# A change to a kernel

A Trainium2 kernel in Tile for eight cores. Each change is traced through the code before it is run; then its result is given, and at the end why.

## The inputs

From the reference program:

~~~python
kernel_name = 'mk_xattn_ffn_d1_seqx_r2_340537'
~~~

The reference program's inputs, by name, type and shape, before any split over the cores:

~~~text
x: bfloat16 [8, 512, 2048]
ctx_4096: bfloat16 [8, 512, 2048]
L0_ffn_W: bfloat16 [2048, 2048]
L0_ffn_bias: bfloat16 [2048]
L0_ffn_A: bfloat16 [16, 16, 2048]
L0_ffn_Bf: bfloat16 [16, 2048, 16]
L0_ffn_coeffs: bfloat16 [16]
L0_ffn_scales: bfloat16 [16]
~~~

## The kernel

This version passes the check below.

~~~python
import numpy as np
import concourse.bass as bass
import concourse.tile as tile
from concourse import mybir
from concourse.libnrt import (
    PhysicalAddress,
    get_dma_mask_from_physical,
    logical_to_physical_core_id,
)
BF = mybir.dt.bfloat16
FH = mybir.dt.float16
F32 = mybir.dt.float32
OP = mybir.AluOpType
ACT = mybir.ActivationFunctionType
ENG = mybir.EngineType
GROUPS = [list(range(8))]
P = 128
CORES = ("core_a", "core_b", "hbm")
def input_shard_spec():
    return {
        "x": (CORES, None, None),
        "ctx_4096": (CORES, None, None),
        "L0_ffn_W": (CORES, None),
        "L0_ffn_Bf": (None, CORES, None),
    }
def _bases():
    s = 1 / np.sqrt(512.0)
    ks = np.concatenate([[256], np.arange(1, 256)])[None, :]
    cyc, odd = 2 * np.pi * ks / 512, 2 * np.pi * (2 * np.arange(256)[None, :] + 1) / 1024
    j = np.arange(256)[:, None]
    h = np.where(j == 0, 0.5, 1.0)
    FC, FS, NC, NS = (s * f(w * (j - 255.5)) for w in (cyc, odd) for f in (np.cos, np.sin))
    KC, KS, KN, KM = (s * f(w * j) * h for w in (cyc, odd) for f in (np.cos, np.sin))
    FC[:, 0] = 0
    KS[:, 0] = 0
    dc = np.zeros((256, 128))
    dc[:, 0] = h[:, 0] / 1024
    last = np.zeros((128, 128))
    last[0, 0] = 0.5
    wr = np.where(ks.T == 256, 1.0, 2.0)
    t = np.arange(256)[None, :] + 0.5
    IC, IS = wr * np.cos(cyc.T * t), -wr * np.sin(cyc.T * t)
    IC[0] = 0
    HC, HS = np.cos(odd.T * t), -np.sin(odd.T * t)
    fold = lambda m: m.reshape(2, 128, -1).transpose(1, 0, 2).reshape(128, -1)
    fwd = np.concatenate([fold(m) for m in (FC, FS, KC, KS, dc)] + [last] + [fold(m) for m in (KN, KM, NC, NS)], 1)
    inv = np.concatenate([fold(m) for m in (IC, IS, IC / 2, IS / 2, HC, HS)], 1)
    eye = np.eye(128)
    eyes = np.concatenate([eye, eye, eye, -eye], 1)
    return (a.astype(np.float16) for a in (fwd, inv, eyes))
def kernel(tc, ins, outs):
    nc = tc.nc
    x, ctx = ins["x"], ins["ctx_4096"]
    W, A, Bf = ins["L0_ffn_W"], ins["L0_ffn_A"], ins["L0_ffn_Bf"]
    out = outs[0]
    fwd_np, inv_np, eyes_np = _bases()
    fwd_d = nc.inline_tensor(fwd_np, name="fwd_basis")
    inv_d = nc.inline_tensor(inv_np, name="inv_basis")
    eyes_d = nc.inline_tensor(eyes_np, name="eyes")
    NFW = fwd_np.shape[1]
    flip_d = nc.dram_tensor("flip", [256, 2048], FH)
    land = nc.dram_tensor("land", [3, 7, P * 1024], BF)
    from contextlib import ExitStack
    with ExitStack() as es:
        pool = lambda name, bufs=1, **k: es.enter_context(tc.sbuf_pool(name=name, bufs=bufs, **k))
        const = pool("const")
        keep = pool("keep")
        small = pool("small", 4)
        mids = ExitStack()
        mpool = lambda name, bufs: mids.enter_context(tc.sbuf_pool(name=name, bufs=bufs))
        mid, dbl, tri, quad = mpool("mid", 1), mpool("dbl", 2), mpool("tri", 3), mpool("quad", 4)
        ps = es.enter_context(tc.psum_pool(name="ps", bufs=2))
        xt = keep.tile([P, 4, 2048], BF, name="xt")
        x2 = xt[:].bitcast(FH)
        wall = keep.tile([P, 8, 16, 256], FH, name="wall")
        wmine = keep.tile([P, 16, 256], FH, name="wmine")
        fwd = const.tile([P, NFW], FH, name="fwd")
        inv = const.tile([P, 6, 2, 256], FH, name="inv")
        eyes = const.tile([P, 512], FH, name="eyes")
        vl = const.tile([P, 2048], BF, name="vl")
        eyeb = const.tile([P, P], BF, name="eyeb")
        bt = const.tile([P, 2, 256], FH, name="bt")
        eps = const.tile([P, 1], F32, name="eps")
        junk = const.tile([P, 1], F32, name="junk")
        avg = const.tile([P, P], FH, name="avg")
        xi = const.tile([P, 2], mybir.dt.int32, name="xi")
        ki = const.tile([P, 2, 4], mybir.dt.int32, name="ki")
        ones = const.tile([1, P], FH, name="ones")
        yi = const.tile([P, 2], mybir.dt.int32, name="yi")
        mv1 = const.tile([P, 4, 2], F32, name="mv1")
        rs1 = const.tile([P, 4], F32, name="rs1")
        wa = wall[:, 0:2].rearrange("p a j o -> p (a j o)").bitcast(BF).rearrange("p (i d) -> p i d", i=4)
        mrow = wall[:, 3, 0, :]
        jk = wall[:, 2, 0:8].rearrange("p j o -> p (j o)")
        tt, ts = nc.vector.tensor_tensor, nc.vector.tensor_scalar
        at = bass.IndirectOffsetOnAxis
        order, first_order = ExitStack(), ExitStack()
        order.enter_context(tc.manual_schedule(engines={ENG.PE, ENG.Activation, ENG.DVE}))
        first_order.enter_context(tc.manual_schedule(engines={ENG.Pool, ENG.SP}))
        nc.vector.memset(eps[:], 1e-5)
        nc.vector.memset(avg[:], -1 / 2048.0)
        nc.vector.memset(ones[:], 1.0)
        nc.scalar.activation(junk[:], eps[:], ACT.Sqrt)
        nc.gpsimd.iota(xi[:], pattern=[[-P, 2]], base=511, channel_multiplier=-1)
        for j in range(2):
            nc.sync.dma_start(out=xt[:, j, :], in_=x[0, j * P : (j + 1) * P, :])
            last_x = nc.gpsimd.indirect_dma_start(out=xt[:, 2 + j, :], out_offset=None, in_=x[0], in_offset=at(ap=xi[:, j : j + 1], axis=0))
        nc.gpsimd.iota(ki[:], pattern=[[-P * 4, 2], [1, 4]], base=1020, channel_multiplier=-4)
        nc.gpsimd.iota(yi[:], pattern=[[-P, 2]], base=255, channel_multiplier=-1)
        kts = []
        def load_ctx(c):
            kt = dbl.tile([P, 4, 512], BF, name="kt")
            first = nc.sync.dma_start(out=kt[:, 0:2, :], in_=ctx[0, 255:511, c * 512 : (c + 1) * 512].rearrange("(j p) f -> p j f", p=P))
            for j in range(2):
                nc.gpsimd.indirect_dma_start(
                    out=kt[:, 2 + j, :],
                    out_offset=None,
                    in_=ctx[0].rearrange("r (c f) -> (r c) f", c=4),
                    in_offset=at(ap=ki[:, j, c : c + 1], axis=0),
                )
            nc.sync.dma_start(out=vl[:, c * 512 : (c + 1) * 512], in_=ctx[0, 511, c * 512 : (c + 1) * 512].partition_broadcast(P))
            kts.append(kt)
            return first
        load_ctx(0)
        nc.gpsimd.dma_start(out=fwd[:, 0:2432], in_=fwd_d[:, 0:2432])
        nc.gpsimd.dma_start(out=inv[:, 0:2], in_=inv_d[:, 0:1024].rearrange("p (m t f) -> p m t f", m=2, t=2))
        tc.add_manual_dep(
            load_ctx(1).ins,
            last_x.ins.name,
            mybir.DependencyInfo(mybir.DependencyClass.Sync, mybir.DependencyReason.DATA),
            reason="x first",
        )
        nc.gpsimd.dma_start(out=fwd[:, 2432:NFW], in_=fwd_d[:, 2432:NFW])
        bfl = wall[:, 3, 2:4, :].bitcast(BF)
        cw = small.tile([P, 2, 2], BF, name="cw", bufs=1)
        wv = small.tile([P, 2], F32, name="wv", bufs=1)
        def load_weights():
            nc.sync.dma_start(out=eyes[:], in_=eyes_d[:, :])
            nc.sync.dma_start(out=wa[:, 0:2, :], in_=W[:, :].rearrange("(h p) d -> p h d", p=P))
            for h in range(2):
                nc.sync.dma_start(
                    out=bfl[:, h, :].rearrange("p (e r) -> p e r", e=16),
                    in_=Bf[:, h * P : (h + 1) * P, :].rearrange("e o r -> o e r"),
                )
                for i, nm in enumerate(("L0_ffn_coeffs", "L0_ffn_scales")):
                    src = ins[nm][h * 8 : (h + 1) * 8].unsqueeze(1).unsqueeze(2).to_broadcast([8, 16, 1])
                    nc.sync.dma_start(out=cw[:, h, i : i + 1], in_=src)
            nc.sync.dma_start(out=wa[:, 2:4, :], in_=A[:, :, :].rearrange("e r d -> (e r) d").rearrange("(h p) d -> p h d", p=P))
            nc.sync.dma_start(out=inv[:, 2:6], in_=inv_d[:, 1024:3072].rearrange("p (m t f) -> p m t f", m=4, t=2))
        FC, FS, KC, KS, KN, KM, NC, NS = range(8)
        fb = lambda m, t, f: fwd[:, m * 512 + (m >= 4) * 384 + t * 256 + f * P :][:, 0:P]
        IC, IS, GC, GS, HC, HS = range(6)
        vl2 = vl[:].bitcast(FH)
        def dft(dst, m, src, extra=(), tag="a"):
            if tag == "a":
                pt = ps.tile([P, 2, 512], F32, name="dftps", tag="a")
                out = [pt[:, 0, :], pt[:, 1, :]]
            else:
                out = [ps.tile([P, 512], F32, name="dftps1", tag=tag)[:] for _ in range(2)]
            for f in range(2):
                mms = [(fb(m, t, f), src[:, t, :]) for t in range(2)] + (list(extra) if f == 0 else [])
                for i, (a, b) in enumerate(mms):
                    nc.tensor.matmul(out[f], lhsT=a, rhs=b, start=(i == 0), stop=(i == len(mms) - 1))
                if tag != "a":
                    nc.scalar.copy(dst[:, f, :], out[f])
            if tag == "a":
                nc.scalar.copy(dst, pt[:])
        KF, K, QF, Q, S = ([None] * 4 for _ in range(5))
        def k_fold(c, eng, parts=range(3)):
            cs = slice(c * 512, (c + 1) * 512)
            kt = kts[c]
            if 0 in parts:
                KF[c] = dbl.tile([P, 2, 512], FH, name="ke"), kt[:, 0:2, :].bitcast(FH)
            ke, ko = KF[c]
            if 0 in parts:
                eng.tensor_tensor(out=ke[:], in0=kt[:, 0:2, :], in1=kt[:, 2:4, :], op=OP.add)
            if 1 in parts:
                eng.tensor_tensor(out=ko, in0=kt[:, 0:2, :], in1=kt[:, 2:4, :], op=OP.subtract)
            if 2 in parts:
                eng.tensor_tensor(out=ke[:], in0=ke[:], in1=vl2[:, cs].unsqueeze(1).to_broadcast([P, 2, 512]), op=OP.subtract)
        def k_cyc(c, parts=(0, 1)):
            ke, ko = KF[c]
            if 0 in parts:
                K[c] = tri.tile([P, 4, 512], FH, name="kc"), tri.tile([P, 4, 512], FH, name="ks")
                dft(K[c][0][:, 0:2], KC, ke)
            if 1 in parts:
                const_part = [(fwd[:, 2048 + t * P : 2176 + t * P], ke[:, t, :]) for t in range(2)]
                const_part.append((fwd[0:1, 2304:2432], vl2[0:1, c * 512 : (c + 1) * 512]))
                dft(K[c][1][:, 0:2], KS, ko, const_part)
        def k_odd(c):
            (ke, ko), (kc, ks) = KF[c], K[c]
            dft(kc[:, 2:4], KN, ke)
            dft(ks[:, 2:4], KM, ko)
        def q_fold(c, eng=nc.vector):
            cs = slice(c * 512, (c + 1) * 512)
            xn = dbl.tile([P, 4, 512], FH, name="xn")
            qe = dbl.tile([P, 2, 512], FH, name="qe")
            QF[c] = qe, xn[:, 0:2, :]
            for j in range(4):
                ts(out=xn[:, j, :], in0=xt[:, j, cs], scalar1=mv1[:, j, 0:1], scalar2=rs1[:, j : j + 1], op0=OP.subtract, op1=OP.mult)
            eng.tensor_tensor(out=qe[:], in0=xn[:, 0:2, :], in1=xn[:, 2:4, :], op=OP.add)
            eng.tensor_tensor(out=xn[:, 0:2, :], in0=xn[:, 0:2, :], in1=xn[:, 2:4, :], op=OP.subtract)
        def q_dft(c):
            qe, qo = QF[c]
            Q[c] = qc, qs = mid.tile([P, 2, 512], FH, name="qc"), mid.tile([P, 2, 512], FH, name="qs")
            dft(qc[:], FC, qe)
            dft(qs[:], FS, qo)
        def cross(c):
            (qc, qs), (kc, ks) = Q[c], K[c]
            S[c] = s = mid.tile([P, 2, 2, 512], FH, name="S")
            tt(out=s[:, 0], in0=qc[:], in1=kc[:, 0:2], op=OP.mult)
            tt(out=s[:, 1], in0=qc[:], in1=ks[:, 0:2], op=OP.mult)
            tt(out=qc[:], in0=qs[:], in1=ks[:, 0:2], op=OP.mult)
            tt(out=qs[:], in0=qs[:], in1=kc[:, 0:2], op=OP.mult)
            tt(out=s[:, 0], in0=s[:, 0], in1=qc[:], op=OP.add)
            tt(out=s[:, 1], in0=s[:, 1], in1=qs[:], op=OP.subtract)
        scs, eos = {}, {}
        def corr(c, ct):
            cp = ps.tile([P, 2, 256], F32, name="cp", tag="corr")
            for m in range(2):
                for f in range(2):
                    nc.tensor.matmul(cp[:, m, :], lhsT=S[c][:, m, f, ct * P : (ct + 1) * P], rhs=inv[:, IC + m, f, :], start=(f == 0), stop=(f == 1))
            eo = dbl.tile([P, 2, 256], F32, name="eo")
            nc.scalar.copy(eo[:], cp[:])
            eos[c, ct] = eo
        def corr_sum(c, ct):
            eo = eos[c, ct]
            sc = quad.tile([P, 2, 257], F32, name="sc")
            scs[c, ct] = sc
            flat = sc[:].rearrange("p a b -> p (a b)")
            pool_tt = nc.gpsimd.tensor_tensor
            pool_tt(out=flat[:, 1:256], in0=eo[:, 0, 0:255], in1=eo[:, 1, 0:255], op=OP.add)
            pool_tt(out=flat[:, 257:512], in0=eo[:, 0, 1:256], in1=eo[:, 1, 1:256], op=OP.subtract)
            pool_tt(out=flat[:, 512:513], in0=eo[:, 0, 255:256], in1=eo[:, 1, 255:256], op=OP.add)
            pool_tt(out=flat[:, 0:1], in0=eo[:, 0, 0:1], in1=eo[:, 1, 0:1], op=OP.subtract)
        wns = {}
        def top(c, cts):
            ws = []
            for ct in cts:
                m8, n8 = small.tile([P, 8], F32, name="m8"), small.tile([P, 8], F32, name="n8")
                nm = small.tile([P, 2], F32, name="nm")
                ex = quad.tile([P, 2, 256], FH, name="ex")
                rest = dbl.tile([P, 2, 256], F32, name="rest")
                wns[c, ct] = ex, nm
                ws.append((scs[c, ct][:, :, 0:256], m8, n8, nm, ex, rest))
            for cp, m8, n8, nm, ex, rest in ws:
                nc.vector.max(out=m8[:], in_=cp)
            for cp, m8, n8, nm, ex, rest in ws:
                ts(out=nm[:, 0:1], in0=m8[:, 0:1], scalar1=-1.0, scalar2=None, op0=OP.mult)
                nc.scalar.activation(ex[:], cp, ACT.Exp, bias=nm[:, 0:1], scale=1.0)
            for cp, m8, n8, nm, ex, rest in ws:
                nc.vector.match_replace(out=rest[:], in_to_replace=m8[:], in_values=cp, imm_value=-3.0e38)
            for cp, m8, n8, nm, ex, rest in ws:
                nc.vector.max(out=n8[:], in_=rest[:])
            for cp, m8, n8, nm, ex, rest in ws:
                nc.vector.scalar_tensor_tensor(out=ex[:], in0=cp, scalar=n8[:, 3:4], in1=ex[:], op0=OP.is_ge, op1=OP.mult, accum_out=nm[:, 1:2])
            for cp, m8, n8, nm, ex, rest in ws:
                nc.vector.reciprocal(nm[:, 1:2], nm[:, 1:2])
        def top_scale(c, ct):
            ex, nm = wns[c, ct]
            nc.scalar.mul(ex[:], ex[:], nm[:, 1:2])
        WF = [None] * 4
        def w_fold(c, ct):
            if ct == 0:
                WF[c] = mid.tile([P, 4, 512], FH, name="wf")
            wn = wns[c, ct][0]
            wp = ps.tile([P, 4, P], F32, name="wp", tag="corr")
            for t in range(2):
                o2 = wp[:, 2 * t : 2 * t + 2, :]
                for h in range(2):
                    nc.tensor.matmul(o2, lhsT=wn[:, h, t * P : (t + 1) * P], rhs=eyes[:, h * 256 : (h + 1) * 256], start=(h == 0), stop=(h == 1))
            nc.scalar.copy(WF[c][:, :, ct * P : (ct + 1) * P], wp[:])
        WS = [None] * 4
        def w_dft(c, parts=(0, 1)):
            wfr = WF[c][:].rearrange("p (t e) c -> p e t c", e=2)
            if 0 in parts:
                new = (lambda nm: mid.tile([P, 4, 512], FH, name=nm)) if c < 3 else (lambda nm: dbl.tile([P, 4, 512], FH, name="xn"))
                WS[c] = new("wc"), new("ws")
            wc, ws = WS[c]
            other = "a" if c < 3 else "conv"
            for i in parts:
                dft(wc[:, 2 * i : 2 * i + 2], (FC, NC)[i], wfr[:, 0])
                dft(ws[:, 2 * i : 2 * i + 2], (FS, NS)[i], wfr[:, 1], tag=other)
        PR = [None] * 4
        def conv_mul(c):
            (kc, ks), (wc, ws) = K[c], WS[c]
            pr = mid.tile([P, 4, 512], FH, name="pr")[:] if c < 3 else mid.tile([P, 2, 2, 512], FH, name="S")[:].rearrange("p a b f -> p (a b) f")
            PR[c] = pr, kc
            for h in (slice(0, 4),) if c < 3 else (slice(0, 2), slice(2, 4)):
                tt(out=pr[:, h], in0=kc[:, h], in1=wc[:, h], op=OP.mult)
                tt(out=kc[:, h], in0=kc[:, h], in1=ws[:, h], op=OP.mult)
                tt(out=wc[:, h], in0=ks[:, h], in1=wc[:, h], op=OP.mult)
                tt(out=ws[:, h], in0=ks[:, h], in1=ws[:, h], op=OP.mult)
                tt(out=kc[:, h], in0=kc[:, h], in1=wc[:, h], op=OP.subtract)
                tt(out=pr[:, h], in0=pr[:, h], in1=ws[:, h], op=OP.add)
        cvs, evs, uvs = {}, {}, {}
        def conv(c, i):
            t, o = divmod(i, 2)
            re, im = PR[c]
            cv = cvs[c, i] = ps.tile([P, 512], F32, name="cv", tag="conv")
            g, h = ((GC, re), (HS, im)) if o == 0 else ((HC, re), (GS, im))
            mms = [(inv[:, m, f, t * P : (t + 1) * P], src[:, f + (2 if m >= HC else 0), :]) for m, src in (g, h) for f in range(2)]
            if o == 0:
                mms.insert(0, (ones[:], K[c][1][0:1, 0, :]))
            for k, (a, b) in enumerate(mms):
                nc.tensor.matmul(cv[:], lhsT=a, rhs=b, start=(k == 0), stop=(k == len(mms) - 1))
        def conv_out(c, i, eng=None):
            t, o = divmod(i, 2)
            if o == 0:
                evs[c, t] = mid.tile([P, 2, 512], FH, name="ev")
            ev = evs[c, t]
            nc.scalar.copy(ev[:, o, :], cvs[c, i][:])
            if o == 1:
                eng = eng or nc.gpsimd
                uv = uvs[c, t] = mid.tile([P, 2, 512], FH, name="uv")
                eng.tensor_tensor(out=uv[:, 0, :], in0=ev[:, 0, :], in1=ev[:, 1, :], op=OP.add)
                eng.tensor_tensor(out=uv[:, 1, :], in0=ev[:, 0, :], in1=ev[:, 1, :], op=OP.subtract)
        def residual(c, t, eng):
            both = slice(t, t + 3, 2)
            cs = slice(c * 512, (c + 1) * 512)
            eng.tensor_tensor(out=x2[:, both, cs], in0=uvs[c, t][:], in1=xt[:, both, cs], op=OP.add)
        def w_small():
            tt(out=wv[:], in0=cw[:, :, 0], in1=cw[:, :, 1], op=OP.mult)
            for g in range(2):
                pt = ps.tile([P, 2, P], BF, name="pt", tag="conv")
                for h in range(2):
                    nc.tensor.transpose(pt[:, h, :], bfl[:, h, g * P : (g + 1) * P], eyeb[:])
                ts(out=bt[:, g, :].rearrange("p (h q) -> p h q", h=2), in0=pt[:], scalar1=wv[:, g : g + 1], scalar2=None, op0=OP.mult)
        def w_eff(j):
            pw = ps.tile([P, 2, 256], F32, name="pw", tag="conv")
            for k in range(2):
                ds = slice((j + k) * P, (j + k + 1) * P)
                for g in range(2):
                    nc.tensor.matmul(pw[:, k, :], lhsT=wa[:, 2 + g, ds], rhs=bt[:, g, :], start=(g == 0), stop=False)
                for h in range(2):
                    nc.tensor.matmul(pw[:, k, h * P : (h + 1) * P], lhsT=wa[:, h, ds], rhs=eyes[:, 0:P], start=False, stop=(h == 1))
            nc.scalar.copy(wmine[:, j : j + 2, :], pw[:])
        def w_centre():
            pm = ps.tile([P, 256], F32, name="pm", tag="conv")
            for j in range(16):
                nc.tensor.matmul(pm[:], lhsT=avg[:], rhs=wmine[:, j, :], start=(j == 0), stop=(j == 15))
            return lambda: nc.scalar.copy(mrow, pm[:])
        def w_subtract(j, eng):
            eng.tensor_tensor(out=wmine[:, j : j + 4, :], in0=wmine[:, j : j + 4, :], in1=mrow.unsqueeze(1).to_broadcast([P, 4, 256]), op=OP.add)
        gathers = ExitStack()
        def w_gather():
            cc = gathers.enter_context(tc.collective(replica_groups=GROUPS, shared_outs=[wall[:]], sems=1))
            inc = cc.remote_dma_broadcast_einops(
                wall[:].rearrange("p r j o -> p r (j o)"),
                wmine[:].rearrange("p j o -> p (j o)"),
                remote_sem=cc.sems[0],
                repeat="R p f -> S p R f",
            )
            return lambda: cc.wait_inc(cc.sems[0], inc, acquire=[wall[:]])
        xT = lambda l: wmine[:, (l % 2) * 8 : (l % 2) * 8 + 8, :].rearrange("p a (b q) -> p (a b) q", b=2)
        def transp(l, j0, n):
            tp = ps.tile([P, n, P], FH, name="tp", tag="corr")
            for j in range(n):
                nc.tensor.transpose(tp[:, j, :], x2[:, l, (j0 + j) * P : (j0 + j + 1) * P], eyes[:, 0:P])
            nc.scalar.copy(xT(l)[:, j0 : j0 + n, :], tp[:])
        def ffn(fp, l, o0, js, n=1024, first=0):
            w = min(n, 512)
            for o in range(first, n, 512):
                r = (o0 + o) // 256
                for j in js:
                    nc.tensor.matmul(
                        fp[:, o // 512, 0:w].rearrange("p (r o) -> p r o", o=256),
                        lhsT=xT(l)[:, j, :],
                        rhs=wall[:, r : r + w // 256, j, :],
                        start=(j == 0),
                        stop=(j == 15),
                    )
        double_last = lambda c: nc.scalar.mul(vl2[:, c * 512 : (c + 1) * 512], vl[:, c * 512 : (c + 1) * 512], 2.0)
        double_last(0)
        sm = small.tile([P, 2], F32, name="sm")
        nc.scalar.activation(jk, xt[:, 2, :], ACT.Square, accum_out=sm[:, 1:2])
        nc.scalar.activation(jk, xt[:, 2, :], ACT.Identity, accum_out=sm[:, 0:1])
        load_weights()
        for j in (0, 1, 3):
            st = small.tile([P, 4, 6], F32, name="st")
            for c in range(4):
                nc.vector.bn_stats(out=st[:, c, :], in_=xt[:, j, c * 512 : (c + 1) * 512])
            nc.vector.bn_aggr(out=mv1[:, j, :], in_=st[:])
        ts(out=sm[:], in0=sm[:], scalar1=1 / 2048.0, scalar2=None, op0=OP.mult)
        nc.vector.tensor_copy(mv1[:, 2, 0:1], sm[:, 0:1])
        tt(out=mv1[:, 2, 1:2], in0=sm[:, 0:1], in1=sm[:, 0:1], op=OP.mult)
        tt(out=mv1[:, 2, 1:2], in0=sm[:, 1:2], in1=mv1[:, 2, 1:2], op=OP.subtract)
        nc.scalar.activation(rs1[:], mv1[:, :, 1], ACT.Sqrt, bias=eps[:], scale=1.0)
        nc.scalar.activation(junk[:], rs1[:, 0:1], ACT.Exp, scale=0.0)
        k_fold(0, nc.vector)
        nc.vector.reciprocal(rs1[:], rs1[:])
        q_fold(0)
        warm = ps.tile([P, 512], F32, name="warm", tag="conv")
        for i in range(32):
            nc.tensor.matmul(warm[:], lhsT=avg[:], rhs=xt[:, i // 12, (i % 4) * 512 : (i % 4 + 1) * 512], start=True, stop=True)
        k_cyc(0)
        double_last(1)
        k_fold(1, nc.gpsimd)
        q_dft(0)
        q_fold(1)
        cross(0)
        k_odd(0)
        k_cyc(1)
        nc.vector.tensor_copy(eyeb[:], eyes[:, 0:P])
        w_small()
        corr(0, 0)
        corr_sum(0, 0)
        corr(0, 1)
        corr_sum(0, 1)
        load_ctx(2)
        q_dft(1)
        corr(0, 2)
        corr_sum(0, 2)
        corr(0, 3)
        corr_sum(0, 3)
        for c in range(3):
            if c > 0:
                corr_sum(c, 2)
                corr_sum(c, 3)
                top_scale(c - 1, 2)
                top_scale(c - 1, 3)
            top(c, (0, 1))
            if c == 0:
                k_odd(1)
                load_ctx(3)
                double_last(2)
                k_fold(2, nc.gpsimd)
            if c > 0:
                k_cyc(c + 1, [1])
                w_fold(c - 1, 2)
                w_fold(c - 1, 3)
                if c == 1:
                    mean_out()
                w_dft(c - 1)
                if c == 1:
                    for j in range(0, 16, 4):
                        w_subtract(j, nc.gpsimd)
                    gathered = w_gather()
                    double_last(3)
                    k_fold(3, nc.gpsimd)
            else:
                for j in range(0, 10, 2):
                    w_eff(j)
            top_scale(c, 0)
            top_scale(c, 1)
            if c > 0:
                w_fold(c, 0)
                w_fold(c, 1)
            else:
                for j in range(10, 16, 2):
                    w_eff(j)
            cross(c + 1)
            corr(c + 1, 0)
            corr(c + 1, 1)
            corr_sum(c + 1, 0)
            corr_sum(c + 1, 1)
            if c < 2:
                q_fold(c + 2)
            else:
                top(2, (2, 3))
            if c > 0:
                k_odd(c + 1)
                if c == 2:
                    corr(3, 2)
                    corr(3, 3)
                    corr_sum(3, 2)
                    corr_sum(3, 3)
                    top_scale(2, 2)
                    top_scale(2, 3)
                    w_fold(2, 2)
                    w_fold(2, 3)
                conv_mul(c - 1)
            else:
                w_fold(0, 0)
                w_fold(0, 1)
            if c > 0:
                conv(c - 1, 0)
                conv(c - 1, 1)
                conv_out(c - 1, 0)
                conv_out(c - 1, 1)
            if c < 2:
                top(c, (2, 3))
                q_dft(c + 2)
                corr(c + 1, 2)
                corr(c + 1, 3)
            if c > 0:
                residual(c - 1, 0, nc.gpsimd)
            if c > 0:
                conv(c - 1, 2)
                conv(c - 1, 3)
                conv_out(c - 1, 2)
                conv_out(c - 1, 3)
            if c < 2:
                k_cyc(c + 2, [0])
            if c == 0:
                mean_out = w_centre()
            if c == 1:
                residual(0, 1, nc.gpsimd)
        residual(1, 1, nc.gpsimd)
        gathered()
        gathers.close()
        top(3, (0, 1))
        w_dft(2, [0])
        top(3, (2, 3))
        w_dft(2, [1])
        top_scale(3, 0)
        top_scale(3, 1)
        w_fold(3, 0)
        w_fold(3, 1)
        transp(0, 0, 8)
        fps = [ps.tile([P, 2, 512], F32, name="fp", tag="a")]
        conv_mul(2)
        top_scale(3, 2)
        top_scale(3, 3)
        w_fold(3, 2)
        w_fold(3, 3)
        w_dft(3)
        conv(2, 0)
        conv(2, 1)
        conv_out(2, 0)
        conv_out(2, 1)
        nc.scalar.activation(junk[:], wns[3, 3][1][:, 1:2], ACT.Sqrt)
        residual(2, 0, nc.gpsimd)
        conv_mul(3)
        conv(2, 2)
        conv(2, 3)
        conv_out(2, 2)
        conv_out(2, 3)
        residual(2, 1, nc.gpsimd)
        ffn(fps[0], 0, 0, range(6))
        transp(1, 0, 8)
        ffn(fps[0], 0, 0, range(6, 8))
        transp(1, 0, 8)
        first_order.close()
        bias = vl
        nc.sync.dma_start(out=bias[:], in_=ins["L0_ffn_bias"][:].partition_broadcast(P))
        stats = {}
        def rstd2(l, cs):
            if l not in stats:
                stats[l] = small.tile([P, 4, 6], F32, name="st2"), small.tile([P, 4], F32, name="mv2")
            st, mv = stats[l]
            for c in cs:
                nc.vector.bn_stats(out=st[:, c, :], in_=x2[:, l, c * 512 : (c + 1) * 512])
            if 3 in cs:
                nc.vector.bn_aggr(out=mv[:, 0:2], in_=st[:])
                nc.scalar.activation(mv[:, 3:4], mv[:, 1:2], ACT.Sqrt, bias=eps[:], scale=1.0)
                nc.vector.reciprocal(mv[:, 3:4], mv[:, 3:4])
        def add_bias(l, c0, n):
            cs = slice(c0 * 512, (c0 + n) * 512)
            tt(out=x2[:, l, cs], in0=x2[:, l, cs], in1=bias[:, cs], op=OP.add)
        fps.append(ps.tile([P, 2, 512], F32, name="fp", tag="a"))
        ffn(fps[1], 0, 1024, range(8))
        transp(0, 8, 4)
        ffn(fps[0], 0, 0, range(8, 12))
        transp(1, 8, 4)
        rstd2(0, range(3))
        add_bias(0, 0, 3)
        rstd2(1, range(3))
        conv(3, 0)
        conv_out(3, 0)
        conv(3, 1)
        conv_out(3, 1, nc.vector)
        residual(3, 0, nc.vector)
        rstd2(0, [3])
        ffn(fps[1], 0, 1024, range(8, 12))
        transp(0, 12, 4)
        add_bias(0, 3, 1)
        conv(3, 2)
        conv_out(3, 2)
        conv(3, 3)
        conv_out(3, 3, nc.vector)
        residual(3, 1, nc.vector)
        nc.sync.dma_start(out=flip_d[:, :].rearrange("(t p) d -> p t d", p=P), in_=x2[:, 2:4, :])
        for j in range(2):
            nc.gpsimd.indirect_dma_start(out=x2[:, 2 + j, :], out_offset=None, in_=flip_d[:, :], in_offset=at(ap=yi[:, j : j + 1], axis=0))
        mids.close()
        fin = pool("fin", 1, reuse_waits="tile")
        pieces = [(l, o0, 1024) for l in range(3) for o0 in (0, 1024)] + [(3, 0, 512), (3, 512, 512), (3, 1024, 512), (3, 1536, 256), (3, 1792, 256)]
        lands = []
        for k, (l, o0, n) in enumerate(pieces):
            if k < 3:
                lands.append(land[k].rearrange("r (p o) -> p r o", p=P))
            else:
                lands.append(fin.tile([P, 7, n], BF, name=f"land{k}")[:])
        def finish_cols(cc, k, fp, mv):
            l, o0, n = pieces[k]
            ob = fin.tile([P, 1024], BF, name="ob", bufs=4)
            os_ = slice(o0, o0 + n)
            nc.vector.scalar_tensor_tensor(out=ob[:, 0:n], in0=fp.rearrange("p a b -> p (a b)")[:, 0:n], scalar=mv[:, 3:4], in1=x2[:, l, os_], op0=OP.mult, op1=OP.add)
            ls = slice(l * P, (l + 1) * P)
            ld = lands[k]
            for arm in tc.SwitchCoreId([ENG.Pool, ENG.SP], n=128):
                r = arm.logical % 8
                base = arm.logical - r
                phys = lambda q: logical_to_physical_core_id(base + q, arm.node_id_4, trn_type="TRN2")
                if r == 0:
                    if k == 0:
                        cc.wait_entry_barrier(synchronizes=[land[:]] + lands[3:])
                    tot = sum(bin(get_dma_mask_from_physical(phys(q), arm.pa.phys)).count("1") for q in range(1, 8))
                    nc.sync.dma_start(out=out[0, ls, os_], in_=ob[:, 0:n])
                    cc.wait_inc(cc.sems[k], tot, acquire=[ld])
                    nc.sync.dma_start(out=out[1:8, ls, os_].rearrange("r p o -> p r o"), in_=ld)
                else:
                    dp = PhysicalAddress.from_phys(phys(0), node_id=arm.node_id_4)
                    cc.remote_dma(
                        ld[:, r - 1, :],
                        ob[:, 0:n],
                        remote_sem=cc.sems[k],
                        pid=dp.pnc,
                        routing_id=dp.rid,
                        dma_engine_mask=get_dma_mask_from_physical(arm.pa.phys, dp.phys),
                    )
        with tc.collective(replica_groups=GROUPS, shared_outs=[land[:]] + lands[3:], sems=len(pieces)) as cc:
            for k, (l, o0, n) in enumerate(pieces):
                if o0 == 0 and l > 0:
                    rstd2(l, [3] if l == 1 else range(4))
                    add_bias(l, 0, 4)
                if l == 0:
                    fp = fps[k]
                    ffn(fp, l, o0, range(12, 16))
                else:
                    fp = ps.tile([P, 2, 512], F32, name="fp", tag="a")
                    ffn(fp, l, o0, range(16), n)
                if k == 0:
                    transp(1, 12, 4)
                elif o0 == 0 and l < 3:
                    transp(l + 1, 0, 8)
                    transp(l + 1, 8, 8)
                finish_cols(cc, k, fp[:], stats[l][1])
        order.close()
~~~

## The check

Each version is built for the chip and then run in the instruction-level simulator with its race detector on. The run must end, and the outputs must be finite and agree with the reference within bounds. A version can fail by a data race, a semaphore race, a deadlock, NaN or inf, wrong values, a read of memory that it has not written, or a refusal by the build. The simulator fills memory that was never written with NaN and refuses most reads of bytes that still belong to an earlier tile. Tile gives a tile its slot at its first write; tiles of one tag take their slots in the order in which the code first writes them, while other ready work may be reordered; a deadlock over slots is found when the kernel is built. The race detector takes semaphore waits and drains, with what follows from them, as order. Queue order serves between TensorE's matmuls and transposes, except in the row-tile case below; on another engine it does not order a compute instruction's write after an earlier compute instruction's read, whatever the distance. It also counts as data races, when nothing orders them, two engines on one PSUM bank and 32-partition quadrant, reads included; two matmuls from different row tiles of one tiling mode into one bank and quadrant; and two Pool instructions in which different Q7 cores both read or both write the same 16 partitions, the cores being counted from each operand's start partition. A wait on an engine's compute instruction covers its earlier compute instructions. Most reads of SBUF or PSUM bytes last written under another tensor's name are refused, padding included.

## Change 1, to the kernel above

~~~diff
--- before.py
+++ after.py
@@ -431,7 +431,11 @@
                 w_fold(c - 1, 3)
                 if c == 1:
                     mean_out()
-                w_dft(c - 1)
+                w_dft(c - 1, [0])
+                if c == 2:
+                    cross(3)
+                    top(2, (2, 3))
+                w_dft(c - 1, [1])
                 if c == 1:
                     for j in range(0, 16, 4):
                         w_subtract(j, nc.gpsimd)
@@ -449,15 +453,14 @@
             else:
                 for j in range(10, 16, 2):
                     w_eff(j)
-            cross(c + 1)
+            if c < 2:
+                cross(c + 1)
             corr(c + 1, 0)
             corr(c + 1, 1)
             corr_sum(c + 1, 0)
             corr_sum(c + 1, 1)
             if c < 2:
                 q_fold(c + 2)
-            else:
-                top(2, (2, 3))
             if c > 0:
                 k_odd(c + 1)
                 if c == 2:
@@ -470,6 +473,8 @@
                     w_fold(2, 2)
                     w_fold(2, 3)
                 conv_mul(c - 1)
+                if c == 2:
+                    top(3, (0, 1))
             else:
                 w_fold(0, 0)
                 w_fold(0, 1)
@@ -485,6 +490,11 @@
                 corr(c + 1, 3)
             if c > 0:
                 residual(c - 1, 0, nc.gpsimd)
+            if c == 2:
+                w_dft(2, [0])
+                top(3, (2, 3))
+                top_scale(3, 0)
+                top_scale(3, 1)
             if c > 0:
                 conv(c - 1, 2)
                 conv(c - 1, 3)
@@ -499,16 +509,9 @@
         residual(1, 1, nc.gpsimd)
         gathered()
         gathers.close()
-        top(3, (0, 1))
-        w_dft(2, [0])
-        top(3, (2, 3))
         w_dft(2, [1])
-        top_scale(3, 0)
-        top_scale(3, 1)
         w_fold(3, 0)
         w_fold(3, 1)
-        transp(0, 0, 8)
-        fps = [ps.tile([P, 2, 512], F32, name="fp", tag="a")]
         conv_mul(2)
         top_scale(3, 2)
         top_scale(3, 3)
@@ -517,9 +520,9 @@
         w_dft(3)
         conv(2, 0)
         conv(2, 1)
+        transp(0, 0, 8)
         conv_out(2, 0)
         conv_out(2, 1)
-        nc.scalar.activation(junk[:], wns[3, 3][1][:, 1:2], ACT.Sqrt)
         residual(2, 0, nc.gpsimd)
         conv_mul(3)
         conv(2, 2)
@@ -527,10 +530,6 @@
         conv_out(2, 2)
         conv_out(2, 3)
         residual(2, 1, nc.gpsimd)
-        ffn(fps[0], 0, 0, range(6))
-        transp(1, 0, 8)
-        ffn(fps[0], 0, 0, range(6, 8))
-        transp(1, 0, 8)
         first_order.close()
         bias = vl
         nc.sync.dma_start(out=bias[:], in_=ins["L0_ffn_bias"][:].partition_broadcast(P))
@@ -548,45 +547,62 @@
         def add_bias(l, c0, n):
             cs = slice(c0 * 512, (c0 + n) * 512)
             tt(out=x2[:, l, cs], in0=x2[:, l, cs], in1=bias[:, cs], op=OP.add)
-        fps.append(ps.tile([P, 2, 512], F32, name="fp", tag="a"))
-        ffn(fps[1], 0, 1024, range(8))
-        transp(0, 8, 4)
-        ffn(fps[0], 0, 0, range(8, 12))
-        transp(1, 8, 4)
+        pieces = [(l, o0, 1024) for l in range(3) for o0 in (0, 1024)] + [(3, 0, 512), (3, 512, 512), (3, 1024, 512), (3, 1536, 256), (3, 1792, 256)]
+        def finish(ob, k, fp):
+            l, o0, n = pieces[k]
+            nc.vector.scalar_tensor_tensor(
+                out=ob[:, 0:n],
+                in0=fp.rearrange("p a b -> p (a b)")[:, 0:n],
+                scalar=stats[l][1][:, 3:4],
+                in1=x2[:, l, o0 : o0 + n],
+                op0=OP.mult,
+                op1=OP.add,
+            )
+        fps = [ps.tile([P, 2, 512], F32, name="fp", tag="a")]
+        nc.scalar.activation(junk[:], wns[3, 3][1][:, 1:2], ACT.Sqrt)
+        ffn(fps[0], 0, 0, range(8))
+        transp(1, 0, 8)
         rstd2(0, range(3))
-        add_bias(0, 0, 3)
         rstd2(1, range(3))
         conv(3, 0)
+        conv(3, 1)
         conv_out(3, 0)
-        conv(3, 1)
         conv_out(3, 1, nc.vector)
         residual(3, 0, nc.vector)
         rstd2(0, [3])
-        ffn(fps[1], 0, 1024, range(8, 12))
+        transp(0, 8, 4)
+        ffn(fps[0], 0, 0, range(8, 12))
         transp(0, 12, 4)
-        add_bias(0, 3, 1)
+        add_bias(0, 0, 4)
+        ffn(fps[0], 0, 0, range(12, 16))
+        ob0 = mid.tile([P, 2, 512], FH, name="qc")[:].rearrange("p a b -> p (a b)").bitcast(BF)
+        finish(ob0, 0, fps[0][:])
         conv(3, 2)
+        conv(3, 3)
         conv_out(3, 2)
-        conv(3, 3)
         conv_out(3, 3, nc.vector)
         residual(3, 1, nc.vector)
+        transp(1, 8, 8)
+        fps.append(ps.tile([P, 2, 512], F32, name="fp", tag="a"))
         nc.sync.dma_start(out=flip_d[:, :].rearrange("(t p) d -> p t d", p=P), in_=x2[:, 2:4, :])
         for j in range(2):
             nc.gpsimd.indirect_dma_start(out=x2[:, 2 + j, :], out_offset=None, in_=flip_d[:, :], in_offset=at(ap=yi[:, j : j + 1], axis=0))
         mids.close()
         fin = pool("fin", 1, reuse_waits="tile")
-        pieces = [(l, o0, 1024) for l in range(3) for o0 in (0, 1024)] + [(3, 0, 512), (3, 512, 512), (3, 1024, 512), (3, 1536, 256), (3, 1792, 256)]
         lands = []
         for k, (l, o0, n) in enumerate(pieces):
             if k < 3:
                 lands.append(land[k].rearrange("r (p o) -> p r o", p=P))
             else:
                 lands.append(fin.tile([P, 7, n], BF, name=f"land{k}")[:])
-        def finish_cols(cc, k, fp, mv):
+        def finish_cols(cc, k, fp):
             l, o0, n = pieces[k]
-            ob = fin.tile([P, 1024], BF, name="ob", bufs=4)
             os_ = slice(o0, o0 + n)
-            nc.vector.scalar_tensor_tensor(out=ob[:, 0:n], in0=fp.rearrange("p a b -> p (a b)")[:, 0:n], scalar=mv[:, 3:4], in1=x2[:, l, os_], op0=OP.mult, op1=OP.add)
+            if k == 0:
+                ob = ob0
+            else:
+                ob = fin.tile([P, 1024], BF, name="ob", bufs=4)[:]
+                finish(ob, k, fp)
             ls = slice(l * P, (l + 1) * P)
             ld = lands[k]
             for arm in tc.SwitchCoreId([ENG.Pool, ENG.SP], n=128):
@@ -617,14 +633,13 @@
                     add_bias(l, 0, 4)
                 if l == 0:
                     fp = fps[k]
-                    ffn(fp, l, o0, range(12, 16))
+                    if k == 1:
+                        ffn(fp, l, o0, range(16))
                 else:
                     fp = ps.tile([P, 2, 512], F32, name="fp", tag="a")
                     ffn(fp, l, o0, range(16), n)
-                if k == 0:
-                    transp(1, 12, 4)
-                elif o0 == 0 and l < 3:
+                if o0 == 0 and l in (1, 2):
                     transp(l + 1, 0, 8)
                     transp(l + 1, 8, 8)
-                finish_cols(cc, k, fp[:], stats[l][1])
+                finish_cols(cc, k, fp[:])
         order.close()
~~~

### Trace

1. The hunks, in the diff's order.
- c == 2: `w_dft(1)` is split, with `cross(3)` and `top(2, (2, 3))` between its halves (tags `S`, `ex`, `nm`, `rest`, PSUM `a`). The later `cross(c + 1)` is limited to c < 2.
- `top(3, (0, 1))` follows `conv_mul(1)`. `w_dft(2, [0])`, `top(3, (2, 3))` and `top_scale(3, 0/1)` move into the loop before `conv(1, 2)`.
- After the loop, `transp(0, 0, 8)` moves behind `conv(2, 1)` (PSUM `corr`, `wmine`), and the early ffn calls go.
- `pieces` and `finish` are defined earlier. Piece 0 is completed before `mids.close()`, into `ob0`, a `mid` tile of tag `qc`.
- `conv(3, 1)` and `conv(3, 3)` precede the copies of the tile before them. `transp(1, 8, 8)` and `fps[1]` now stand just before the flip.
- `finish_cols` takes `ob0` for k == 0. Piece 1 does all 16 ffn steps inside the collective.

2. Are the operands of `cross(3)` written? `k_cyc(2 + 1, [1])` stands above it and writes `ks[:, 0:2]`. `k_cyc(3, [0])` and `q_dft(3)` ran in trip c = 1. Slot `S` held S[2], last read by `corr(2, 3)` in trip 1. This closes.

3. Does `top(2, (2, 3))` find its data and slots? `corr_sum(2, 2)` and `corr_sum(2, 3)` open trip 2. `ex` has 4 slots, and tiles 10 and 11 take those of ex(1,2) and ex(1,3), read by `w_fold(1, 2)` and `w_fold(1, 3)` just above. `nm` goes to the slots of nm(1,2) and nm(1,3), last read by `top_scale(c - 1, ...)` at the head of the trip. `rest` turns over within DVE order. No wait points forward.

4. Does splitting `w_dft(1)` jam PSUM tag `a`? Its two slots are emptied by ACT copies. Between the halves ACT has only two Exps, which wait for DVE's `max`, and DVE's `cross(3)` waits for copies already issued. ACT then reaches the copies of part 1. No cycle.

5. `top(3, (0, 1))` takes ex slots of (2,0) and (2,1), read by `w_fold(2, 0)` and `w_fold(2, 1)` earlier in trip 2; their nm was read by `top_scale(2, 0)` and `top_scale(2, 1)`. `sc(3, 0)` comes from `corr_sum(3, 0)`, above. `top(3, (2, 3))` takes the slots of ex(2,2) and ex(2,3), read by `w_fold(2, 2)` and `w_fold(2, 3)` before `conv_mul(1)`. These close.

6. `w_dft(2, [0])` writes `wc` and `ws`, which have one buffer each. Does anything still read wc(1)? `conv_mul(1)` was the last reader; `conv(1, i)` reads `PR`, which holds `pr` and `kc`. WF[2] is complete, and `w_fold(3, 0)` overwrites it only after `w_dft(2, [1])`. Closed.

7. `transp(0, 0, 8)` reads columns 0 to 1023 of row block 0. They need `residual(0, 0)` and `residual(1, 0)`, both in the loop. It writes `wmine[:, 0:4]` after `gathered()` and `gathers.close()`, as a later writer of the broadcast's source. The tile is 8 × 128 × 2 = 2048 bytes, one bank. Closed.

8. Is piece 0's sum right? `ffn(fps[0], 0, 0, ...)` runs j = 0–7, 8–11, 12–15, with start only at j = 0 and stop at 15, each 512 columns in its own bank. `transp(0, 8, 4)` reads c = 2, done by `residual(2, 0)`; `transp(0, 12, 4)` reads c = 3, done by `residual(3, 0, nc.vector)`. `add_bias(0, 0, 4)` comes after all three transposes and after `rstd2(0, [3])`, so neither sees the bias. `finish` then has `mv[:, 3:4]` ready. The values hold.

9. Later pieces: `transp(1, 8, 8)` follows `residual(3, 1)` and precedes `add_bias(1, 0, 4)` at k = 2. Piece 1 reads `xT(0)` before `transp(2, ...)` overwrites it at k = 2. At k = 4, `transp(3, ...)` overwrites `xT(1)` after piece 3. The changed condition `l in (1, 2)` drops no block. Closed.

10. The two `conv` tiles fit: `cv` 3,0 and 3,1 take the two `conv` banks, and ACT empties both before `conv(3, 2)`. The pairs add no third live tile.

11. `ob0`: `mid.tile([P, 2, 512], FH, name="qc")` is 2048 bytes, and bitcast it gives 1024 bf16 per partition. The slot's former user, Q[3]'s qc, was last read in `cross(3)`. The write by `finish(ob0, 0, fps[0][:])` is legal: one PSUM input, SBUF output.

12. Who reads `ob0`, and when? Only `finish_cols` at k = 0: `nc.sync.dma_start(out=out[0, ls, os_], in_=ob[:, 0:n])` on core 0 and `cc.remote_dma(ld[:, r - 1, :], ob[:, 0:n], ...)` on the others. Both stand after `mids.close()` and after `fin = pool("fin", 1, reuse_waits="tile")`. Before the change every `ob` came from `fin`, so no tile of `mids` was read past the close.

13. Does `fin` cover those bytes? `fin` holds three lands of 14336, three of 7168, two of 3584 and four `ob` of 2048: 43008 + 21504 + 7168 + 8192 = 79872 bytes. `mids` holds mid 28672, dbl 32768, tri 24576, quad about 12320: about 98300. `keep` is 90112 and `const` with `small` roughly 24000, so together the space is nearly the 208 KiB that the Trainium skill's SBUF page gives as usable. `fin` must therefore lie in the freed range. `mid` is the first pool of that range and `qc` its first tag, so with pools laid in a stack `qc` falls under `fin`'s first bytes, which are lands. The exact addresses are not printed.

14. What follows? A tile is released only after all its accessors, and with `reuse_waits="tile"` the land over `qc` waits for that release. `ob0`'s last accessors are inside the collective opened with `shared_outs=[land[:]] + lands[3:]`. On core 0 the arm first runs `cc.wait_entry_barrier(synchronizes=[land[:]] + lands[3:])`, and only after it reads `ob`. The collective, opened with those lands in `shared_outs`, likely needs the slot under `ob0`; the slot needs the read; the read stands inside the collective. On the other cores the send of `ob0` likewise belongs to the collective. That is a cycle.

15. Could it instead be no cycle? If the close had ended `ob0`'s life, the read would be of bytes handed to a land, which is another failure. It is harmless only if the land's bytes are not claimed until piece 3 arrives, or if `qc` lies outside `fin`. The printed code states neither.

16. Weighing: the schedule moves, slots, PSUM groups and values all close. The single open place is `ob0`, read after its pool is closed and from inside a collective whose shared outputs take over its bytes. The likeliest first failure is a wait that cannot be met over that slot, found at build; a refused read is second. Placement and the exact handling of closed pools are unseen, so some chance of a pass remains.

Verdict before the run: it deadlocks (chance of passing: 35 in 100).

### Result

The version deadlocked.

~~~text
concourse.bass_interp.DeadlockException: Deadlock detected!
Tile fp_2135 (needed by I-2136, InstMatmult from kernel.py::366) is waiting for a slot of tag 'a' of pool 'ps' (bufs=2); all of that tag's slots are held by fp_1517, fp_1919.
If the tiles on a line above must be live at the same time, raise bufs= for their tag or give some of them another tag.
Core 0, ins I-1528, BassTilePoolBoundary (release boundary of pool mid) from kernel.py::590 deadlocked waiting for instruction I-1627, InstDMACopy from kernel.py::616 to complete in instruction I-1528
Core 0, ins I-1528, BassTilePoolBoundary (release boundary of pool mid) from kernel.py::590 deadlocked waiting for instruction I-1602, InstRemoteDMAHostgenTriggerAnt from kernel.py::621 to complete in instruction I-1528
Core 0, ins I-1528, BassTilePoolBoundary (release boundary of pool mid) from kernel.py::590 deadlocked waiting for instruction I-1577, InstRemoteDMAHostgenTriggerAnt from kernel.py::621 to complete in instruction I-1528
Core 0, ins I-1528, BassTilePoolBoundary (release boundary of pool mid) from kernel.py::590 deadlocked waiting for instruction I-1553, InstRemoteDMAHostgenTriggerAnt from kernels/kernel.p
~~~

## Why change 1 failed

Another version passed the same check. Against the failing version:

~~~diff
--- before.py
+++ after.py
@@ -575,7 +575,7 @@
         transp(0, 12, 4)
         add_bias(0, 0, 4)
         ffn(fps[0], 0, 0, range(12, 16))
-        ob0 = mid.tile([P, 2, 512], FH, name="qc")[:].rearrange("p a b -> p (a b)").bitcast(BF)
+        ob0 = fwd[:, 0:1024].bitcast(BF)
         finish(ob0, 0, fps[0][:])
         conv(3, 2)
         conv(3, 3)
~~~

`ob0 = mid.tile([P, 2, 512], FH, name="qc")...` puts piece 0's output in pool `mid`. `mids.close()` then comes before the only readers, the `out[0, ls, os_]` copy and the `cc.remote_dma` calls in `finish_cols`. The message shows the release boundary I-1528 of `mid` waiting for I-1627, I-1602, I-1577 and others. Counted from `mids.close()` at line 590, lines 616 and 621 of the message are that copy and those sends.

`fin` is opened after the boundary. Its `ob` and land tiles likely wait for `mid`'s bytes, so pieces 1 and 2 cannot finish. `fp_1517` and `fp_1919`, likely theirs, then hold both slots of tag `a`, and `fp_2135` gets none.

The edge that closes the cycle is not printed. The readers belong to a collective whose `shared_outs` include lands of `fin`; likely it needs those lands, and so the boundary, before the readers can run, while the boundary needs the readers. The deciding rule comes from the message: a pool's release boundary waits for every access to its tiles.

The repair's line `ob0 = fwd[:, 0:1024].bitcast(BF)` removes the cause. `fwd` is in `const`, which stays open throughout. Its columns 0 to 1023 are FC and FS, last read in `w_dft(3)` before `finish(ob0, ...)`. This cures the fault. The build stops while ordering instructions, so there is no program.

The trace in hindsight. The forecast was right. Steps 12 and 14 decided it: `ob0` is read after `mids.close()`, inside the collective that owns `fin`'s lands. Step 13's sums recount to 79872 bytes for `fin` and, with slots padded to 32 bytes, 98432 for `mids`.

Step 14's path through the entry barrier is a guess. The message confirms the boundary waiting for the reads, but prints no edge from the reads back to it. Step 13's placement of `qc` under a land also rests on addresses not printed.

The result settles step 15: the release waits for the readers, so no early handover occurred. The passing version does not have that doubt either, since `const` is not closed before the reads.

To carry over. When a change keeps a tile of a closing pool for later use, list every read of it after the close, and check whether those reads depend on tiles of the pool opened over its space.
